# A change to a kernel

A Trainium2 kernel in raw Bass. Each change is traced through the code before it is run; then its result is given, and at the end why.

## The inputs

The reference program's inputs, by name, type and shape:

~~~text
r_bottom_mlp_out: float32 [2048, 128]
ids: int32 [2048, 27]
tbl_0: float32 [1000, 128]
tbl_1: float32 [12500, 128]
tbl_2: float32 [1000, 128]
tbl_3: float32 [1000, 128]
tbl_4: float32 [125000, 128]
tbl_5: float32 [1000, 128]
tbl_6: float32 [1250, 128]
tbl_7: float32 [1250, 128]
tbl_8: float32 [1000, 128]
tbl_9: float32 [1250, 128]
tbl_10: float32 [1000, 128]
tbl_11: float32 [12500, 128]
tbl_12: float32 [1000, 128]
tbl_13: float32 [12500, 128]
tbl_14: float32 [1000, 128]
tbl_15: float32 [1250, 128]
tbl_16: float32 [1250, 128]
tbl_17: float32 [1000, 128]
tbl_18: float32 [1000, 128]
tbl_19: float32 [12500, 128]
tbl_20: float32 [1250, 128]
tbl_21: float32 [1250, 128]
tbl_22: float32 [1250, 128]
tbl_23: float32 [12500, 128]
tbl_24: float32 [1000, 128]
tbl_25: float32 [1250, 128]
tbl_26: float32 [1000, 128]
W_top1: float32 [607, 512]
b_top1: float32 [512]
W_top2: float32 [512, 256]
b_top2: float32 [256]
W_top3: float32 [256, 1]
~~~

## The kernel

This version passes the check below.

~~~python
import concourse.bass as bass
from concourse import mybir
from contextlib import ExitStack
BATCH, FEATURES, D = 2048, 27, 128
SMALL_VOCAB = 1000
ONEHOT_TABLES = 11
HALF, TILE = 256, 128
HALVES = BATCH // HALF
FIRST, LAST = 0, HALVES - 1
PAD = 32
GROUP = 4
J = HALF // GROUP
PG = FEATURES - 1
PAIRS = FEATURES * PG // 2
CHUNKS = 3
TRIOS = 8
TRIO_AT = tuple(CHUNKS * u * (u + 1) // 2 for u in range(TRIOS + 1))
REST = 17
CHUNK = TRIO_AT[TRIOS] + REST
H1, H2 = 512, 256
HIGH, LOW = 0, 1
def is_half(i, h):
    return isinstance(i, int) and i == h
def slots(vocabs):
    onehot = [f for f in range(FEATURES) if vocabs[f] == SMALL_VOCAB][:ONEHOT_TABLES]
    gathered = [f for f in range(FEATURES) if f not in onehot]
    return gathered, onehot
def rest_reads():
    at = TRIO_AT[TRIOS]
    return [(0, at, PG - 2, 0, 17), (1, at, PG - 2, 17, 25), (1, at + 8, PG - 1, 0, 9), (2, at, PG - 1, 9, 26)]
def pair_of(c, p):
    for u in range(TRIOS):
        if TRIO_AT[u] <= p < TRIO_AT[u + 1]:
            n, r = CHUNKS * u + c, p - TRIO_AT[u]
            return (n, r) if r <= n else None
    for rc, at, n, a, b in rest_reads():
        if rc == c and at <= p < at + b - a:
            return n, a + p - at
def pair_row(order, n, r):
    a, b = max(order[n + 1], order[r]), min(order[n + 1], order[r])
    return D + a * (a - 1) // 2 + b
def dlrm_tower(nc, bottom, ids, ids_onehot, tables, w_bottom_a, w_pairs, w_bottom_b, b1, w2, b2, w3, scratch, out):
    fp32, fp32r, i32 = mybir.dt.float32, mybir.dt.float32r, mybir.dt.int32
    ALU = mybir.AluOpType
    ACT = mybir.ActivationFunctionType
    gathered, onehot = slots([t.shape[0] for t in tables])
    NG, NO = len(gathered), len(onehot)
    VB = 8
    VP = SMALL_VOCAB // VB
    VP_A = VP // 16 * 16
    FQ = 4
    TQ = (NG + FQ - 1) // FQ
    RAWS = 5
    units = [tuple(range(q, min(q + 2, NO))) for q in range(0, NO, 2)]
    VS = 2
    parts = [(n, v0) for n in range(len(units)) for v0 in range(0, VB, VS)]
    ID_SLOTS = 3
    HOT_SLOTS = 4
    assert len(units) == 6 and len(parts) % HOT_SLOTS == 0 and TQ == 4 and VP <= 128
    plan = ([("hot", 0), ("hot", 1), ("tile", 0, 0), ("hot", 2), ("tile", 0, 1), ("hot", 3), ("tile", 0, 2), ("hot", 4),
             ("tile", 0, 3), ("hot", 5)] + [("tile", 1, u) for u in range(TQ)])
    BUILDS = len(plan)
    BUILD_BANKS, GRAM_BANKS = 2, 4
    banks = [use[1] % BUILD_BANKS if use[0] == "hot" else
             BUILD_BANKS + use[2] % GRAM_BANKS if use[1] == 0 else (use[2] + len(units)) % BUILD_BANKS for use in plan]
    def bank_slots(u):
        return range(u * FQ, min((u + 1) * FQ, NG))
    def nth(*use):
        return plan.index(use)
    HOTS = len(parts)
    HOTS_INSIDE = HOTS - len(units)
    def parts_of(n):
        return [a for a in range(HOTS) if parts[a][0] == n]
    def ends_unit(a):
        return a == parts_of(parts[a][0])[-1]
    def inside_before(a):
        return len([b for b in range(a) if not ends_unit(b)])
    EARLY = 2
    JT = TILE // GROUP
    DUO = GROUP // 2
    STRIP = DUO * PAD
    GB = JT // 4
    GRAMS = 4
    GM = STRIP + DUO * FEATURES - 1
    EB = JT // 2
    GR = (GROUP - 1) * PAD + PG
    M1, M2 = H1 // 128, H2 // 128
    PAIR_READS = TRIOS + len(rest_reads())
    DENSE = M1 + M2 + 1
    def use_1(i, m):
        return m
    def use_2(i, m):
        return use_1(i, M1 + m)
    def use_y(i):
        return use_1(i, M1 + M2)
    ctx = ExitStack()
    with ctx:
        def sb(name, shape, dt):
            return ctx.enter_context(nc.sbuf_tensor(name, shape, dt))
        def sem(name):
            return ctx.enter_context(nc.semaphore(name))
        KIB = 1024
        arena_at = (nc.sbuf_base + 31) // 32 * 32
        arena = sb("arena", [128, 20 * KIB // 4], fp32)
        weight_arena_at = (nc.sbuf_base + 31) // 32 * 32
        weight_arena = sb("weight_arena", [128, 14 * KIB // 4], fp32)
        def in_arena(name, shape, dt, at):
            return nc.alloc_sbuf_tensor_at(name, shape, dt, offset=arena_at + at)
        def in_weight_arena(name, shape, dt, at):
            return nc.alloc_sbuf_tensor_at(name, shape, dt, offset=weight_arena_at + at)
        raw = in_arena("raw", [128, RAWS, VB * D], fp32, 0)
        gram = in_arena("gram", [GM, 2, DUO, PG, JT], fp32, 0)
        gram_end = in_arena("gram_end", [GR, 2, PG, JT], fp32, 0)
        packed = in_arena("packed", [CHUNKS * JT, GROUP, CHUNK], fp32, 13 * KIB // 2)
        pairX = in_arena("pairX", [CHUNK, 2 * GROUP, CHUNKS, JT], fp32, 13 * KIB)
        h2 = in_arena("h2", [128, M2, HALF], fp32, 16 * KIB)
        y = in_arena("y", [1, HALF], fp32, 18 * KIB)
        w1p_raw = in_weight_arena("w1p_raw", [CHUNK, 3, H1], fp32, 0)
        w1b_raw = in_weight_arena("w1b_raw", [128, H1], fp32, 6 * KIB)
        w1b_more = in_weight_arena("w1b_more", [128, H1], fp32, 12 * KIB)
        pairT = in_weight_arena("pairT", [CHUNK, 2, 2 * GROUP, CHUNKS, JT], fp32r, 0)
        h1 = in_weight_arena("h1", [128, M1, HALF], fp32, 6 * KIB)
        embT = sb("embT", [128, HALF, FEATURES], fp32)
        rows = sb("rows", [128, 2, NG * D], fp32)
        idx = sb("idx", [128, BATCH // TILE, FEATURES], i32)
        table = sb("table", [128, NO, 2, VB * D], fp32r)
        id_raw = sb("id_raw", [128, ID_SLOTS, 2, HALF], i32)
        hot = sb("hot", [128, HOT_SLOTS, VS, 2, HALF], fp32r)
        vocab_i = sb("vocab_i", [128, VB], i32)
        vocab = sb("vocab", [128, VB], fp32)
        ident = sb("ident", [128, 128], fp32)
        bot = sb("bot", [128, HALF], fp32)
        botT = sb("botT", [128, 2, HALF], fp32r)
        w1p = sb("w1p", [CHUNK, 2, 3, H1], fp32r)
        w1b = sb("w1b", [128, 2, H1], fp32r)
        w2s = sb("w2s", [128, M1, H2], fp32)
        w3s = sb("w3s", [128, M2], fp32)
        b1s = sb("b1s", [128, M1], fp32)
        b2s = sb("b2s", [128, M2], fp32)
        ps_build = [ctx.enter_context(nc.psum_tensor(f"ps_build{i}", [128, 512], fp32)) for i in range(BUILD_BANKS)]
        ps_gram = [ctx.enter_context(nc.psum_tensor(f"ps_gram{i}", [128, 1024], fp32)) for i in range(2)]
        ps_dense = [ctx.enter_context(nc.psum_tensor(f"ps_dense{i}", [128, 512], fp32)) for i in range(2)]
        consts_made = sem("consts_made")
        weights_in = sem("weights_in")
        idx_in = [sem(f"idx_in{s}") for s in range(2)]
        rows_in = [[sem(f"rows_in{t}_{u}") for u in range(TQ)] for t in range(2)]
        raw_in = [sem(f"raw_in{s}") for s in range(RAWS)]
        id_in = [sem(f"id_in{s}") for s in range(ID_SLOTS)]
        bot_in = sem("bot_in")
        gram_out = sem("gram_out")
        pairs_in = sem("pairs_in")
        table_high = sem("table_high")
        table_low = sem("table_low")
        w1b_added = sem("w1b_added")
        weights_high = sem("weights_high")
        weights_low = sem("weights_low")
        loads_begun = sem("loads_begun")
        gathers_begun = sem("gathers_begun")
        hot_made = sem("hot_made")
        hot_used = sem("hot_used")
        built = sem("built")
        emb_done = sem("emb_done")
        grammed = [sem(f"grammed{b}") for b in range(2)]
        gram_dve = sem("gram_dve")
        gram_act = sem("gram_act")
        densed = sem("densed")
        bot_high = sem("bot_high")
        bot_low = sem("bot_low")
        pair_high = sem("pair_high")
        pair_low = sem("pair_low")
        h1_made = sem("h1_made")
        dense_act = sem("dense_act")
        laid = sem("laid")
        backed = sem("backed")
        pack_dve = sem("pack_dve")
        pack_act = sem("pack_act")
        dve_step = sem("dve_step")
        id_shifted = sem("id_shifted")
        out_done = sem("out_done")
        WEIGHT_LOADS = 7
        TILE_OUT = 16 * GROUP
        def gram_piece(t, b):
            src = gram_banks[b][0:GM, 0:GB * DUO * PG].rearrange("p (g c) -> p c g", g=GB)
            return gram[:, t].rearrange("p k n j -> p (k n) j")[:, :, b * GB:(b + 1) * GB], src
        def end_piece(t, b):
            src = gram_banks[2 * t + b][0:GR, 0:EB * PG].rearrange("p (g n) -> p n g", n=PG)
            return gram_end[:, t, :, b * EB:(b + 1) * EB], src
        gram_banks = [b[:, h * 512:(h + 1) * 512] for b in ps_gram for h in (0, 1)]
        end_banks = [*ps_dense, gram_banks[2], gram_banks[3], *ps_build, gram_banks[0]]
        laid_banks = [[gram_banks[2], gram_banks[3], gram_banks[0]], [*ps_build, gram_banks[0]]]
        back_bank = gram_banks[1]
        def build_at(s):
            return (ps_build + gram_banks)[banks[s]]
        def dense_at(i, w):
            return end_banks[w] if is_half(i, LAST) else ps_dense[w % 2]
        def laid_at(t, u):
            bank = laid_banks[t][u // 4]
            return bank[:, u % 4 * 128:(u % 4 + 1) * 128].rearrange("p (k r) -> p k r", k=GROUP)
        def pack_trio(t, u):
            n = TRIO_AT[u + 1] - TRIO_AT[u]
            return packed[:, :, TRIO_AT[u]:TRIO_AT[u + 1]], laid_at(t, u)[0:CHUNKS * JT, :, 0:n]
        def pack_rest(t, s):
            c, at, n, a, b = rest_reads()[s]
            part = slice(c * JT, (c + 1) * JT)
            return packed[part, :, at:at + b - a], laid_at(t, TRIOS + (n - (PG - 2) != c))[part, :, a:b]
        def pairs_back(t):
            return back_bank[0:CHUNK, 0:GROUP * CHUNKS * JT].rearrange("p (k c j) -> p k c j", k=GROUP, c=CHUNKS)
        def tile_groups(t):
            return slice(t * GROUP, (t + 1) * GROUP)
        block = ctx.enter_context(nc.Block())
        @block.sync
        def _(sp):
            def load_idx(s, t0, t1):
                src = ids.rearrange("(t p) f -> p t f", p=TILE)
                sp.dma_start(idx[:, t0:t1, :], src[:, t0:t1, :]).then_inc(idx_in[s], 16)
            def load_ids(at, n):
                unit = units[n]
                src = ids_onehot[unit[0]:unit[-1] + 1, bass.ds(at, HALF)]
                s = n % ID_SLOTS
                sp.dma_start(id_raw[:, s, 0:len(unit), :],
                             src.unsqueeze(0).broadcast_to([128, len(unit), HALF])).then_inc(id_in[s], 16)
            def load_bottom(at):
                sp.dma_start(bot[:, :], bottom[:, bass.ds(at, HALF)]).then_inc(bot_in, 16)
            def load_table(q):
                src = tables[onehot[q]].rearrange("(p v) d -> p (v d)", v=VB)
                sp.dma_start(raw[0:VP_A, q % RAWS, :], src[0:VP_A, :]).then_inc(raw_in[q % RAWS], 16)
                sp.dma_start(raw[VP_A:VP, q % RAWS, :], src[VP_A:VP, :]).then_inc(raw_in[q % RAWS], 16)
            def store(i, at):
                sp.wait_ge(dense_act, (M2 + 1) * (i + 1))
                sp.sem_inc(loads_begun, 1)
                sp.dma_start(out[bass.ds(at, HALF), :].rearrange("b o -> o b"), y[:, :]).then_inc(out_done, 16)
            def next_ids(i, m, at, n):
                sp.wait_ge(hot_made, HOTS * i + parts_of(m)[-1] + 1)
                sp.sem_inc(loads_begun, 1)
                load_ids(at, n)
            def next_bottom(i, at):
                sp.wait_ge(bot_low, i)
                sp.sem_inc(loads_begun, 1)
                load_bottom(at)
            def write_gram(i, t):
                sp.wait_ge(gram_dve, GRAMS * i + 2 * (t + 1))
                sp.wait_ge(gram_act, GRAMS * i + 2 * (t + 1))
                sp.sem_inc(loads_begun, 1)
                for k in range(GROUP):
                    row = k // DUO * STRIP + k % DUO * FEATURES
                    src = gram[row:row + PG, t, k % DUO, :, :].rearrange("p n j -> p (n j)")
                    sp.dma_start(scratch[t * GROUP + k, :, :, :].rearrange("r n j -> r (n j)"), src).then_inc(gram_out, 16)
            def read_pairs(i):
                sp.wait_ge(gram_out, TILE_OUT * 2 * (i + 1))
                sp.sem_inc(loads_begun, 1)
                for u in range(TRIOS):
                    p, n = TRIO_AT[u], TRIO_AT[u + 1] - TRIO_AT[u]
                    src = scratch[:, 0:n, CHUNKS * u:CHUNKS * (u + 1), :].rearrange("g r n j -> r g (n j)")
                    sp.dma_start(pairX[p:p + n].rearrange("p g c j -> p g (c j)"), src).then_inc(pairs_in, 16)
                for c, p, n, a, b in rest_reads():
                    sp.dma_start(pairX[p:p + b - a, :, c, :],
                                 scratch[:, a:b, n, :].rearrange("g r j -> r g j")).then_inc(pairs_in, 16)
            def half(i, at, more=True):
                next_ids(i, 0, at, 3)
                write_gram(i - 1, 1)
                next_ids(i, 1, at, 4)
                read_pairs(i - 1)
                next_ids(i, 2, at, 5)
                if more:
                    next_ids(i, 3, at + HALF, 0)
                next_bottom(i, at)
                if more:
                    next_ids(i, 4, at + HALF, 1)
                    next_ids(i, 5, at + HALF, 2)
                    write_gram(i, 0)
                store(i - 1, at - HALF)
            load_idx(0, 0, 1)
            load_ids(0, 0)
            load_table(0)
            load_ids(0, 1)
            load_table(1)
            load_table(2)
            load_ids(0, 2)
            load_table(3)
            load_idx(1, 1, BATCH // TILE)
            load_table(4)
            for q in range(RAWS, NO):
                sp.wait_ge(table_low, q - RAWS + 1)
                sp.sem_inc(loads_begun, 1)
                load_table(q)
                if q == 6:
                    next_ids(0, 0, 0, 3)
                if q == 8:
                    next_ids(0, 1, 0, 4)
                if q == 9:
                    next_ids(0, 2, 0, 5)
            load_bottom(0)
            next_ids(0, 3, HALF, 0)
            next_ids(0, 4, HALF, 1)
            next_ids(0, 5, HALF, 2)
            write_gram(0, 0)
            half(1, HALF)
            with sp.Fori(2, LAST) as i:
                half(i, sp.snap(i * HALF))
            half(LAST, LAST * HALF, False)
            store(LAST, LAST * HALF)
            sp.wait_ge(out_done, 16 * HALVES)
        @block.gpsimd
        def _(pool):
            nc.gpsimd.iota(vocab_i[:, :], pattern=[[1, VB]], base=0, channel_multiplier=VB).then_inc(consts_made, 1)
            nc.gpsimd.memset(ident[:, :], 0.0).then_inc(consts_made, 1)
            pool.wait_ge(consts_made, 2)
            nc.gpsimd.affine_select(out=ident[:, :], in_=ident[:, :], compare_op=ALU.not_equal, fill=1.0, base=0,
                                    pattern=[[-1, 128]], channel_multiplier=1).then_inc(consts_made, 1)
            def gather(i, t):
                for u in range(TQ):
                    if i > 0:
                        pool.wait_ge(built, BUILDS * (i - 1) + nth("tile", t, u) + 1)
                    pool.sem_inc(gathers_begun, 1)
                    for s in bank_slots(u):
                        f = gathered[s]
                        nc.gpsimd.indirect_dma_start(
                            rows[:, t, s * D:(s + 1) * D], None, tables[f],
                            bass.IndirectOffsetOnAxis(idx[:, 2 * i + t, f:f + 1], 0)).then_inc(rows_in[t][u], 16)
            pool.wait_ge(idx_in[0], 16)
            gather(0, 0)
            pool.wait_ge(idx_in[1], 16)
            gather(0, 1)
            for i in range(1, HALVES):
                for t in range(2):
                    gather(i, t)
        @block.vector
        def _(dve):
            def low_part(dst, whole, high):
                return nc.vector.tensor_tensor(dst, whole, high.bitcast(fp32), ALU.subtract)
            def split_table(q):
                dve.wait_ge(table_high, q + 1)
                low_part(table[0:VP, q, LOW, :], raw[0:VP, q % RAWS, :], table[0:VP, q, HIGH, :]).then_inc(table_low, 1)
            def make_hot(i, a):
                n, v0 = parts[a]
                w = len(units[n])
                shifted = id_raw[0:VP, n % ID_SLOTS, 0:w, :].bitcast(fp32)
                if v0 == 0:
                    s = n % ID_SLOTS
                    per_half = len(range(s, len(units), ID_SLOTS))
                    dve.wait_ge(id_in[s], 16 * (per_half * i + n // ID_SLOTS + 1))
                    nc.vector.tensor_scalar(shifted, id_raw[0:VP, n % ID_SLOTS, 0:w, :], vocab[0:VP, 0:1], None,
                                            ALU.subtract).then_inc(id_shifted, 1)
                    dve.wait_ge(id_shifted, len(units) * i + n + 1)
                if a >= HOT_SLOTS or not is_half(i, FIRST):
                    h, used = (i, a - HOT_SLOTS) if a >= HOT_SLOTS else (i - 1, a - HOT_SLOTS + HOTS)
                    if ends_unit(used):
                        dve.wait_ge(built, BUILDS * h + nth("hot", parts[used][0]) + 1)
                    else:
                        dve.wait_ge(hot_used, HOTS_INSIDE * h + inside_before(used) + 1)
                for v in range(VS):
                    last = nc.vector.tensor_scalar(hot[0:VP, a % HOT_SLOTS, v, 0:w, :], shifted, float(v0 + v), None,
                                                   ALU.is_equal)
                last.then_inc(hot_made, 1)
            def empty_gram(i, t):
                if t == 0 and not is_half(i, FIRST):
                    dve.wait_ge(gram_out, TILE_OUT * 2 * i)
                if is_half(i, LAST):
                    dve.wait_ge(grammed[0], GRAMS * LAST + t + 1)
                    nc.vector.tensor_copy(*end_piece(t, 0)).then_inc(gram_dve, 1)
                else:
                    for n in range(2):
                        dve.wait_ge(grammed[0], GRAMS * i + 2 * t + n + 1)
                        nc.vector.tensor_copy(*gram_piece(t, 2 * n + 0)).then_inc(gram_dve, 1)
            def bottom_low(i):
                dve.wait_ge(bot_high, i + 1)
                low_part(botT[:, LOW, :], bot[:, :], botT[:, HIGH, :]).then_inc(bot_low, 1)
            def pairs_low(i, t):
                dve.wait_ge(pair_high, 2 * i + t + 1)
                g = tile_groups(t)
                whole = pairs_back(t) if is_half(i, LAST) else pairX[:, g]
                low_part(pairT[:, LOW, g], whole, pairT[:, HIGH, g]).then_inc(pair_low, 1)
            def pack(t):
                dve.wait_ge(laid, 3 * t + 1)
                for u in range(0, TRIOS // 2):
                    nc.vector.tensor_copy(*pack_trio(t, u))
                dve.wait_ge(laid, 3 * t + 3)
                nc.vector.tensor_copy(*pack_rest(t, 1))
                nc.vector.tensor_copy(*pack_rest(t, 2)).then_inc(pack_dve, 1)
            def add_w1b():
                dve.wait_ge(weights_in, 16 * WEIGHT_LOADS)
                nc.vector.tensor_tensor(w1b_raw[:, :], w1b_raw[:, :], w1b_more[:, :], ALU.add).then_inc(w1b_added, 1)
            def split_weights():
                dve.wait_ge(weights_high, 1)
                low_part(w1p[:, LOW, :, :], w1p_raw[:, :, :], w1p[:, HIGH, :, :]).then_inc(weights_low, 1)
                dve.wait_ge(weights_high, 2)
                low_part(w1b[:, LOW, :], w1b_raw[:, :], w1b[:, HIGH, :]).then_inc(weights_low, 1)
            def half(i, more=True):
                for a in range(HOT_SLOTS, HOTS):
                    make_hot(i, a)
                    if a == HOT_SLOTS + 1:
                        bottom_low(i - 1)
                    if is_half(i, FIRST + 1) and a == HOTS - 4:
                        add_w1b()
                if is_half(i, FIRST + 1):
                    split_weights()
                for t in range(2):
                    pairs_low(i - 1, t)
                if more:
                    grams(i)
            def grams(i):
                for t in range(2):
                    empty_gram(i, t)
                    make_hot(i + 1, 2 * t)
                    make_hot(i + 1, 2 * t + 1)
            dve.wait_ge(consts_made, 1)
            nc.vector.tensor_copy(vocab[:, :], vocab_i[:, :]).then_inc(dve_step, 1)
            dve.wait_ge(dve_step, 1)
            for n, unit in enumerate(units):
                for a in parts_of(n):
                    make_hot(FIRST, a)
                for q in unit:
                    split_table(q)
            grams(FIRST)
            half(1)
            with dve.Fori(2, LAST) as i:
                half(i)
            half(LAST, False)
            empty_gram(LAST, 0)
            pack(0)
            pairs_low(LAST, 0)
            bottom_low(LAST)
            empty_gram(LAST, 1)
            pack(1)
            pairs_low(LAST, 1)
        @block.scalar
        def _(act):
            def load_weights():
                for dst, src in ((w1b_raw[:, :], w_bottom_a), (w1b_more[:, :], w_bottom_b),
                                 (w1p_raw[:, :, :], w_pairs.rearrange("(c p) h -> p c h", c=CHUNKS)),
                                 (w2s[:, :, :], w2.rearrange("(c p) h -> p c h", p=128)),
                                 (w3s[:, :], w3), (b1s[:, :], b1), (b2s[:, :], b2)):
                    act.dma_start(dst, src).then_inc(weights_in, 16)
            def split_table(q):
                act.wait_ge(raw_in[q % RAWS], 32 * (q // RAWS + 1))
                nc.scalar.copy(table[0:VP, q, HIGH, :], raw[0:VP, q % RAWS, :]).then_inc(table_high, 1)
            def split_weights(n):
                if n == 1:
                    act.wait_ge(weights_in, 16 * WEIGHT_LOADS)
                    nc.scalar.copy(w1p[:, HIGH, :, :], w1p_raw[:, :, :]).then_inc(weights_high, 1)
                if n == 3:
                    act.wait_ge(w1b_added, 1)
                    nc.scalar.copy(w1b[:, HIGH, :], w1b_raw[:, :]).then_inc(weights_high, 1)
                if n == 4:
                    act.wait_ge(weights_low, 2)
            def emb_hot(i, p):
                s = nth("hot", p)
                act.wait_ge(built, BUILDS * i + s + 1)
                n = len(units[p])
                src = build_at(s)[:, 0:n * HALF].rearrange("p (q b) -> p b q", q=n)
                f = NG + units[p][0]
                nc.scalar.copy(embT[:, :, f:f + n], src).then_inc(emb_done, 1)
            def emb_tile(i, t, u):
                s = nth("tile", t, u)
                n = len(bank_slots(u))
                act.wait_ge(built, BUILDS * i + s + 1)
                src = build_at(s)[:, 0:n * 128].rearrange("p (f b) -> p b f", f=n)
                nc.scalar.copy(embT[:, t * TILE:(t + 1) * TILE, u * FQ:u * FQ + n], src).then_inc(emb_done, 1)
            def empty_gram(i, t):
                if t == 0 and not is_half(i, FIRST):
                    act.wait_ge(gram_out, TILE_OUT * 2 * i)
                if is_half(i, LAST):
                    act.wait_ge(grammed[1], GRAMS * LAST + t + 1)
                    nc.scalar.copy(*end_piece(t, 1)).then_inc(gram_act, 1)
                else:
                    for n in range(2):
                        act.wait_ge(grammed[1], GRAMS * i + 2 * t + n + 1)
                        nc.scalar.copy(*gram_piece(t, 2 * n + 1)).then_inc(gram_act, 1)
            def bottom_high(i):
                act.wait_ge(bot_in, 16 * (i + 1))
                nc.scalar.copy(botT[:, HIGH, :], bot[:, :]).then_inc(bot_high, 1)
            def pairs_high(i, t):
                g = tile_groups(t)
                if is_half(i, LAST):
                    act.wait_ge(backed, t + 1)
                    whole = pairs_back(t)
                else:
                    act.wait_ge(pairs_in, 16 * PAIR_READS * (i + 1))
                    whole = pairX[:, g]
                nc.scalar.copy(pairT[:, HIGH, g], whole).then_inc(pair_high, 1)
            def pack(t):
                act.wait_ge(laid, 3 * t + 2)
                for u in range(TRIOS // 2, TRIOS):
                    nc.scalar.copy(*pack_trio(t, u))
                act.wait_ge(laid, 3 * t + 3)
                nc.scalar.copy(*pack_rest(t, 0))
                nc.scalar.copy(*pack_rest(t, 3)).then_inc(pack_act, 1)
            def layer1(i, m):
                w = use_1(i, m)
                act.wait_ge(densed, DENSE * i + w + 1)
                bank = dense_at(i, w)[:, 0:HALF]
                nc.scalar.activation(h1[:, m, :], bank, ACT.Relu, bias=b1s[:, m:m + 1]).then_inc(h1_made, 1)
            def layer2(i, m):
                w = use_2(i, m)
                act.wait_ge(densed, DENSE * i + w + 1)
                nc.scalar.activation(h2[:, m, :], dense_at(i, w)[:, 0:HALF], ACT.Relu,
                                     bias=b2s[:, m:m + 1]).then_inc(dense_act, 1)
            def layer3(i):
                w = use_y(i)
                act.wait_ge(densed, DENSE * i + w + 1)
                if not is_half(i, FIRST):
                    act.wait_ge(out_done, 16 * i)
                bank = dense_at(i, w)[0:1, 0:HALF]
                nc.scalar.copy(y[:, :].rearrange("p (t j k) -> p t k j", t=2, k=GROUP),
                               bank.rearrange("p (t k j) -> p t k j", t=2, k=GROUP)).then_inc(dense_act, 1)
            def features(i, dense=None):
                for use in plan[0:BUILDS - TQ + EARLY]:
                    if use[0] == "hot":
                        emb_hot(i, use[1])
                        if is_half(i, FIRST + 1):
                            split_weights(use[1])
                    else:
                        emb_tile(i, use[1], use[2])
                    if use == ("hot", 0) and dense is not None:
                        bottom_high(dense)
            def first_tile(i, dense=None):
                if dense is not None:
                    for t in range(2):
                        pairs_high(dense, t)
                empty_gram(i, 0)
            def second_rows(i, dense=None):
                if dense is not None:
                    layer1(dense, 0)
                    layer1(dense, 1)
                emb_tile(i, 1, 2)
                if dense is not None:
                    layer1(dense, 2)
                    layer1(dense, 3)
                    layer2(dense, 0)
                    layer2(dense, 1)
                if is_half(i, LAST):
                    bottom_high(LAST)
                    pack(0)
                    pairs_high(LAST, 0)
                emb_tile(i, 1, 3)
                if dense is not None:
                    layer3(dense)
            def half(i, dense):
                features(i, dense)
                first_tile(i, dense)
                second_rows(i, dense)
                empty_gram(i, 1)
            for q in range(4):
                split_table(q)
            emb_hot(FIRST, 0)
            split_table(4)
            split_table(5)
            emb_hot(FIRST, 1)
            emb_tile(FIRST, 0, 0)
            split_table(6)
            split_table(7)
            emb_hot(FIRST, 2)
            emb_tile(FIRST, 0, 1)
            split_table(8)
            split_table(9)
            load_weights()
            emb_hot(FIRST, 3)
            emb_tile(FIRST, 0, 2)
            split_table(10)
            emb_hot(FIRST, 4)
            emb_tile(FIRST, 0, 3)
            emb_hot(FIRST, 5)
            for u in range(EARLY):
                emb_tile(FIRST, 1, u)
            first_tile(FIRST)
            second_rows(FIRST)
            empty_gram(FIRST, 1)
            half(1, 0)
            with act.Fori(2, LAST) as i:
                half(i, i - 1)
            half(LAST, LAST - 1)
            pack(1)
            pairs_high(LAST, 1)
            for m in range(M1):
                layer1(LAST, m)
            for m in range(M2):
                layer2(LAST, m)
            layer3(LAST)
        @block.tensor
        def _(pe):
            def build_bank(i, s):
                same = [n for n in range(BUILDS) if banks[n] == banks[s]]
                if s > same[0]:
                    pe.wait_ge(emb_done, BUILDS * i + same[same.index(s) - 1] + 1)
                elif not is_half(i, FIRST):
                    pe.wait_ge(emb_done, BUILDS * (i - 1) + same[-1] + 1)
                    if banks[s] >= BUILD_BANKS:
                        pe.wait_ge(gram_dve, GRAMS * i)
                        pe.wait_ge(gram_act, GRAMS * i)
                return build_at(s)
            def dense_bank(i, w):
                if is_half(i, LAST):
                    if w < 2:
                        pe.wait_ge(dense_act, (M2 + 1) * i - w)
                elif w < 2:
                    if not is_half(i, FIRST):
                        pe.wait_ge(dense_act, (M2 + 1) * i - w)
                elif w < 2 + M1:
                    pe.wait_ge(h1_made, M1 * i + w - 1)
                else:
                    pe.wait_ge(dense_act, (M2 + 1) * i + 1)
                return dense_at(i, w)
            def onehot_unit(i, n):
                s = nth("hot", n)
                bank = build_bank(i, s)
                for a in parts_of(n):
                    v0 = parts[a][1]
                    if is_half(i, FIRST) and v0 == 0:
                        pe.wait_ge(table_low, units[n][-1] + 1)
                    pe.wait_ge(hot_made, HOTS * i + a + 1)
                    for q in range(len(units[n])):
                        for v in range(VS):
                            row = (v0 + v) * D
                            for bits in (HIGH, LOW):
                                last = nc.tensor.matmul(bank[:, q * HALF:(q + 1) * HALF],
                                                        table[0:VP, units[n][q], bits, row:row + D],
                                                        hot[0:VP, a % HOT_SLOTS, v, q, :],
                                                        start=(v0 == v == q == bits == 0),
                                                        stop=(v0 == VB - VS and v == VS - 1 and bits == LOW),
                                                        skip_group_check=True)
                    last.then_inc(built if ends_unit(a) else hot_used, 1)
            def transpose_tile(i, t, u):
                pe.wait_ge(rows_in[t][u], 16 * len(bank_slots(u)) * (i + 1))
                bank = build_bank(i, nth("tile", t, u))
                for f, s in enumerate(bank_slots(u)):
                    last = nc.tensor.transpose(bank[:, f * 128:(f + 1) * 128], rows[:, t, s * D:(s + 1) * D], ident[:, :])
                last.then_inc(built, 1)
            def pair_products(i, t):
                pe.wait_ge(emb_done, BUILDS * i + (BUILDS if t else BUILDS - TQ))
                for b in range(4):
                    if t == 1 and b % 2 == 0:
                        pe.wait_ge(gram_dve, GRAMS * i + b // 2 + 1)
                    if t == 1 and b % 2 == 1:
                        pe.wait_ge(gram_act, GRAMS * i + b // 2 + 1)
                    for g in range(GB):
                        for q in range(2):
                            at = t * TILE + (b * GB + g) * GROUP + q * DUO
                            x = embT[:, at:at + DUO, :]
                            last = nc.tensor.matmul(
                                gram_banks[b][STRIP * q:STRIP * q + GM - STRIP, g * DUO * PG:(g + 1) * DUO * PG],
                                x.rearrange("p k g -> p (k g)")[:, 0:GM - STRIP], x[:, :, 1:FEATURES],
                                start=True, stop=True, tile_position=(0, STRIP * q))
                    last.then_inc(grammed[b % 2], 1)
            def end_products(t):
                pe.wait_ge(emb_done, BUILDS * LAST + (BUILDS if t else BUILDS - TQ))
                for b in range(2):
                    for g in range(EB):
                        for k in range(GROUP):
                            x = embT[:, t * TILE + (b * EB + g) * GROUP + k, :]
                            last = nc.tensor.matmul(gram_banks[2 * t + b][PAD * k:PAD * k + PG, g * PG:(g + 1) * PG],
                                                    x[:, 0:PG], x[:, 1:FEATURES], start=True, stop=True,
                                                    tile_position=(0, PAD * k))
                    last.then_inc(grammed[b], 1)
            def split_product(bank, w, x, first=False, end=False):
                for m, (a, b) in enumerate(((HIGH, HIGH), (HIGH, LOW), (LOW, HIGH))):
                    last = nc.tensor.matmul(bank, w(a), x(b), start=(first and m == 0), stop=(end and m == 2))
                return last
            def layer1_bottom(i, m):
                if m == 0:
                    pe.wait_ge(bot_low, i + 1)
                if m == 0 and is_half(i, FIRST):
                    pe.wait_ge(weights_low, 2)
                split_product(dense_bank(i, use_1(i, m))[:, 0:HALF], lambda a: w1b[:, a, m * 128:(m + 1) * 128],
                              lambda b: botT[:, b, :], first=True)
            def layer1_pairs(i, m):
                if m == 0:
                    pe.wait_ge(pair_low, 2 * (i + 1))
                bank = dense_at(i, use_1(i, m))[:, 0:HALF].rearrange("p (g j) -> p g j", j=JT)
                for c in range(CHUNKS):
                    last = split_product(bank, lambda a: w1p[:, a, c, m * 128:(m + 1) * 128],
                                         lambda b: pairT[:, b, :, c, :], end=(c == CHUNKS - 1))
                last.then_inc(densed, 1)
            def layer2(i, m, chunks=range(M1)):
                w = use_2(i, m)
                bank = dense_bank(i, w) if 0 in chunks else dense_at(i, w)
                cols = slice(m * 128, (m + 1) * 128)
                for c in chunks:
                    if m == 0:
                        pe.wait_ge(h1_made, M1 * i + c + 1)
                    last = nc.tensor.matmul(bank[:, 0:HALF], w2s[:, c, cols], h1[:, c, :], start=(c == 0), stop=(c == M1 - 1))
                if M1 - 1 in chunks:
                    last.then_inc(densed, 1)
            def layer3(i):
                bank = dense_bank(i, use_y(i))
                for c in range(M2):
                    pe.wait_ge(dense_act, (M2 + 1) * i + c + 1)
                    last = nc.tensor.matmul(bank[0:1, 0:HALF], w3s[:, c:c + 1], h2[:, c, :],
                                            start=(c == 0), stop=(c == M2 - 1))
                last.then_inc(densed, 1)
            def relayout(t):
                pe.wait_ge(gram_dve, GRAMS * LAST + t + 1)
                pe.wait_ge(gram_act, GRAMS * LAST + t + 1)
                for b in range(3):
                    for u in range(4 * b, min(4 * (b + 1), TRIOS + 2)):
                        n = CHUNKS * u if u < TRIOS else PG - 2 - (u - TRIOS)
                        rows_u = gram_end[:, t, n:min(n + CHUNKS, PG), :].rearrange("p n j -> p (n j)")
                        m = rows_u.shape[1]
                        last = nc.tensor.transpose(laid_banks[t][b][0:m, u % 4 * 128:u % 4 * 128 + GR], rows_u,
                                                   ident[0:GR, 0:GR])
                    last.then_inc(laid, 1)
            def pairs_home(t):
                pe.wait_ge(pack_dve, t + 1)
                pe.wait_ge(pack_act, t + 1)
                if t == 1:
                    pe.wait_ge(pair_low, 2 * LAST + 1)
                m = CHUNKS * JT
                for k in range(GROUP):
                    last = nc.tensor.transpose(back_bank[0:CHUNK, k * m:(k + 1) * m], packed[:, k, :], ident[0:m, 0:m])
                last.then_inc(backed, 1)
            def features(i):
                for use in plan[0:BUILDS - TQ + EARLY]:
                    if use[0] == "hot":
                        onehot_unit(i, use[1])
                    else:
                        transpose_tile(i, use[1], use[2])
            def first_tile(i):
                if is_half(i, LAST):
                    end_products(0)
                else:
                    pair_products(i, 0)
            def second_rows(i, dense=None):
                if dense is not None:
                    for m in (0, 1):
                        layer1_bottom(dense, m)
                        layer1_pairs(dense, m)
                transpose_tile(i, 1, 2)
                if dense is not None:
                    for m in (2, 3):
                        layer1_bottom(dense, m)
                        layer1_pairs(dense, m)
                    for m in range(M2):
                        layer2(dense, m)
                if is_half(i, LAST):
                    relayout(0)
                    pairs_home(0)
                transpose_tile(i, 1, 3)
                if dense is not None:
                    layer3(dense)
            def second_tile(i):
                if is_half(i, LAST):
                    end_products(1)
                else:
                    pair_products(i, 1)
            def half(i, dense):
                features(i)
                first_tile(i)
                second_rows(i, dense)
                second_tile(i)
            pe.wait_ge(consts_made, 3)
            features(FIRST)
            first_tile(FIRST)
            second_rows(FIRST)
            second_tile(FIRST)
            half(1, 0)
            with pe.Fori(2, LAST) as i:
                half(i, i - 1)
            half(LAST, LAST - 1)
            layer1_bottom(LAST, 0)
            layer1_bottom(LAST, 1)
            relayout(1)
            layer1_bottom(LAST, 2)
            layer1_bottom(LAST, 3)
            pairs_home(1)
            for m in range(M1):
                layer1_pairs(LAST, m)
            for chunks in (range(M1 - 1), [M1 - 1]):
                for m in range(M2):
                    layer2(LAST, m, chunks)
            layer3(LAST)
def kernel(**inputs):
    import numpy as _np
    import concourse.bacc as _bacc
    from concourse import mybir as _mybir
    from concourse.bass_utils import run_bass_kernel_spmd as _run
    nc = _bacc.Bacc("TRN2", target_bir_lowering=False, num_devices=1, dynamic_dma_scratch_size=4096)
    tables = [_np.asarray(inputs[f"tbl_{f}"]) for f in range(FEATURES)]
    ids = _np.asarray(inputs["ids"])
    w1 = _np.asarray(inputs["W_top1"])
    gathered, onehot = slots([t.shape[0] for t in tables])
    bottom = _np.asarray(inputs["r_bottom_mlp_out"])
    by_tile = bottom.reshape(2 * HALVES, TILE // GROUP, GROUP, D).transpose(3, 0, 2, 1).reshape(D, BATCH)
    w_pairs = _np.zeros((3, CHUNK, H1), w1.dtype)
    for c in range(CHUNKS):
        for p in range(CHUNK):
            if pair_of(c, p) is not None:
                w_pairs[c, p] = w1[pair_row(gathered + onehot, *pair_of(c, p))]
    layouts = {
        "bottom": by_tile,
        "ids": ids,
        "ids_onehot": ids[:, onehot].T,
        "w_bottom_a": w1[0:D],
        "w_pairs": w_pairs.reshape(3 * CHUNK, H1),
        "w_bottom_b": w1[D + PAIRS:],
        "b1": _np.asarray(inputs["b_top1"]).reshape(H1 // 128, 128).T,
        "w2": _np.asarray(inputs["W_top2"]),
        "b2": _np.asarray(inputs["b_top2"]).reshape(H2 // 128, 128).T,
        "w3": _np.asarray(inputs["W_top3"]).reshape(H2 // 128, 128).T,
    }
    arrays, args = {}, {}
    def operand(name, a):
        a = _np.ascontiguousarray(a)
        arrays[name + "_dram"] = a
        return nc.dram_tensor(name + "_dram", a.shape, _mybir.dt.from_np(a.dtype), kind="ExternalInput").ap()
    for name, a in layouts.items():
        args[name] = operand(name, a)
    args["tables"] = [operand(f"tbl_{f}", t) for f, t in enumerate(tables)]
    args["scratch"] = nc.dram_tensor("gram_dram", (2 * GROUP, PG, PG, TILE // GROUP), _mybir.dt.float32, kind="Internal").ap()
    args["out"] = nc.dram_tensor("y_dram", (BATCH, 1), _mybir.dt.float32, kind="ExternalOutput").ap()
    dlrm_tower(nc, **args)
    r = _run(nc, [arrays], core_ids=[0])
    return r.results[0]["y_dram"]
~~~

## The check

Each version is built for the chip and then run in the instruction-level simulator with its race detector on. The run must end, and the outputs must be finite and agree with the reference within bounds. A version can fail by a data race, a semaphore race, a deadlock, NaN or inf, wrong values, a read of memory that it has not written, or a refusal by the build. The simulator fills memory that was never written with NaN and refuses most reads of bytes that still belong to an earlier tile.

## Change 1, to the kernel above

~~~diff
--- before.py
+++ after.py
@@ -120,6 +120,8 @@
         w1b_more = in_weight_arena("w1b_more", [128, H1], fp32, 12 * KIB)
         pairT = in_weight_arena("pairT", [CHUNK, 2, 2 * GROUP, CHUNKS, JT], fp32r, 0)
         h1 = in_weight_arena("h1", [128, M1, HALF], fp32, 6 * KIB)
+        h1_parts = in_weight_arena("h1_parts", [128, 2, M1, HALF], fp32r, 6 * KIB)
+        w2_raw = in_weight_arena("w2_raw", [128, M1, H2], fp32, 8 * KIB)
         embT = sb("embT", [128, HALF, FEATURES], fp32)
         rows = sb("rows", [128, 2, NG * D], fp32)
         idx = sb("idx", [128, BATCH // TILE, FEATURES], i32)
@@ -133,7 +135,7 @@
         botT = sb("botT", [128, 2, HALF], fp32r)
         w1p = sb("w1p", [CHUNK, 2, 3, H1], fp32r)
         w1b = sb("w1b", [128, 2, H1], fp32r)
-        w2s = sb("w2s", [128, M1, H2], fp32)
+        w2s = sb("w2s", [128, 2, M1, H2], fp32r)
         w3s = sb("w3s", [128, M2], fp32)
         b1s = sb("b1s", [128, M1], fp32)
         b2s = sb("b2s", [128, M2], fp32)
@@ -169,6 +171,8 @@
         pair_high = sem("pair_high")
         pair_low = sem("pair_low")
         h1_made = sem("h1_made")
+        h1_high = sem("h1_high")
+        h1_low = sem("h1_low")
         dense_act = sem("dense_act")
         laid = sem("laid")
         backed = sem("backed")
@@ -385,6 +389,11 @@
                 low_part(w1p[:, LOW, :, :], w1p_raw[:, :, :], w1p[:, HIGH, :, :]).then_inc(weights_low, 1)
                 dve.wait_ge(weights_high, 2)
                 low_part(w1b[:, LOW, :], w1b_raw[:, :], w1b[:, HIGH, :]).then_inc(weights_low, 1)
+                dve.wait_ge(weights_high, 3)
+                low_part(w2s[:, LOW, :, :], w2_raw[:, :, :], w2s[:, HIGH, :, :]).then_inc(weights_low, 1)
+            def layer1_low(i, m):
+                dve.wait_ge(h1_high, M1 * i + m + 1)
+                low_part(h1_parts[:, LOW, m, :], h1[:, m, :], h1_parts[:, HIGH, m, :]).then_inc(h1_low, 1)
             def half(i, more=True):
                 for a in range(HOT_SLOTS, HOTS):
                     make_hot(i, a)
@@ -397,12 +406,15 @@
                 for t in range(2):
                     pairs_low(i - 1, t)
                 if more:
-                    grams(i)
-            def grams(i):
+                    grams(i, i - 1)
+            def grams(i, dense=None):
                 for t in range(2):
                     empty_gram(i, t)
-                    make_hot(i + 1, 2 * t)
-                    make_hot(i + 1, 2 * t + 1)
+                    for a in (2 * t, 2 * t + 1):
+                        if t == 0 and dense is not None:
+                            layer1_low(dense, 2 * a)
+                            layer1_low(dense, 2 * a + 1)
+                        make_hot(i + 1, a)
             dve.wait_ge(consts_made, 1)
             nc.vector.tensor_copy(vocab[:, :], vocab_i[:, :]).then_inc(dve_step, 1)
             dve.wait_ge(dve_step, 1)
@@ -417,18 +429,22 @@
                 half(i)
             half(LAST, False)
             empty_gram(LAST, 0)
+            for m in range(M1):
+                layer1_low(LAST - 1, m)
             pack(0)
             pairs_low(LAST, 0)
             bottom_low(LAST)
             empty_gram(LAST, 1)
             pack(1)
             pairs_low(LAST, 1)
+            for m in range(M1):
+                layer1_low(LAST, m)
         @block.scalar
         def _(act):
             def load_weights():
                 for dst, src in ((w1b_raw[:, :], w_bottom_a), (w1b_more[:, :], w_bottom_b),
                                  (w1p_raw[:, :, :], w_pairs.rearrange("(c p) h -> p c h", c=CHUNKS)),
-                                 (w2s[:, :, :], w2.rearrange("(c p) h -> p c h", p=128)),
+                                 (w2_raw[:, :, :], w2.rearrange("(c p) h -> p c h", p=128)),
                                  (w3s[:, :], w3), (b1s[:, :], b1), (b2s[:, :], b2)):
                     act.dma_start(dst, src).then_inc(weights_in, 16)
             def split_table(q):
@@ -441,8 +457,9 @@
                 if n == 3:
                     act.wait_ge(w1b_added, 1)
                     nc.scalar.copy(w1b[:, HIGH, :], w1b_raw[:, :]).then_inc(weights_high, 1)
+                    nc.scalar.copy(w2s[:, HIGH, :, :], w2_raw[:, :, :]).then_inc(weights_high, 1)
                 if n == 4:
-                    act.wait_ge(weights_low, 2)
+                    act.wait_ge(weights_low, 3)
             def emb_hot(i, p):
                 s = nth("hot", p)
                 act.wait_ge(built, BUILDS * i + s + 1)
@@ -490,6 +507,8 @@
                 act.wait_ge(densed, DENSE * i + w + 1)
                 bank = dense_at(i, w)[:, 0:HALF]
                 nc.scalar.activation(h1[:, m, :], bank, ACT.Relu, bias=b1s[:, m:m + 1]).then_inc(h1_made, 1)
+                act.wait_ge(h1_made, M1 * i + m + 1)
+                nc.scalar.copy(h1_parts[:, HIGH, m, :], h1[:, m, :]).then_inc(h1_high, 1)
             def layer2(i, m):
                 w = use_2(i, m)
                 act.wait_ge(densed, DENSE * i + w + 1)
@@ -526,20 +545,20 @@
                 if dense is not None:
                     layer1(dense, 2)
                     layer1(dense, 3)
-                    layer2(dense, 0)
-                    layer2(dense, 1)
                 if is_half(i, LAST):
                     bottom_high(LAST)
                     pack(0)
                     pairs_high(LAST, 0)
                 emb_tile(i, 1, 3)
                 if dense is not None:
-                    layer3(dense)
+                    layer2(dense, 0)
+                    layer2(dense, 1)
             def half(i, dense):
                 features(i, dense)
                 first_tile(i, dense)
                 second_rows(i, dense)
                 empty_gram(i, 1)
+                layer3(dense)
             for q in range(4):
                 split_table(q)
             emb_hot(FIRST, 0)
@@ -659,7 +678,7 @@
                 if m == 0:
                     pe.wait_ge(bot_low, i + 1)
                 if m == 0 and is_half(i, FIRST):
-                    pe.wait_ge(weights_low, 2)
+                    pe.wait_ge(weights_low, 3)
                 split_product(dense_bank(i, use_1(i, m))[:, 0:HALF], lambda a: w1b[:, a, m * 128:(m + 1) * 128],
                               lambda b: botT[:, b, :], first=True)
             def layer1_pairs(i, m):
@@ -676,8 +695,9 @@
                 cols = slice(m * 128, (m + 1) * 128)
                 for c in chunks:
                     if m == 0:
-                        pe.wait_ge(h1_made, M1 * i + c + 1)
-                    last = nc.tensor.matmul(bank[:, 0:HALF], w2s[:, c, cols], h1[:, c, :], start=(c == 0), stop=(c == M1 - 1))
+                        pe.wait_ge(h1_low, M1 * i + c + 1)
+                    last = split_product(bank[:, 0:HALF], lambda a: w2s[:, a, c, cols], lambda b: h1_parts[:, b, c, :],
+                                         first=(c == 0), end=(c == M1 - 1))
                 if M1 - 1 in chunks:
                     last.then_inc(densed, 1)
             def layer3(i):
@@ -728,14 +748,13 @@
                     for m in (2, 3):
                         layer1_bottom(dense, m)
                         layer1_pairs(dense, m)
-                    for m in range(M2):
-                        layer2(dense, m)
                 if is_half(i, LAST):
                     relayout(0)
                     pairs_home(0)
                 transpose_tile(i, 1, 3)
                 if dense is not None:
-                    layer3(dense)
+                    for m in range(M2):
+                        layer2(dense, m)
             def second_tile(i):
                 if is_half(i, LAST):
                     end_products(1)
@@ -746,6 +765,7 @@
                 first_tile(i)
                 second_rows(i, dense)
                 second_tile(i)
+                layer3(dense)
             pe.wait_ge(consts_made, 3)
             features(FIRST)
             first_tile(FIRST)
~~~

### Trace

1. Hunks in order.
- Arena: new `h1_parts` [128, 2, 4, 256] fp32r at 6 KiB and `w2_raw` [128, 4, 256] fp32 at 8 KiB. `h1` stays at 6 KiB.
- `w2s` becomes [128, 2, 4, 256] fp32r.
- New semaphores `h1_high` and `h1_low`.
- Vector: a third weight split, `layer1_low`, its calls inside `grams`, and two loops in the last half.
- Scalar: the w2 load goes to `w2_raw`; a copy makes `w2s` HIGH; the wait becomes `weights_low` 3; `layer1` copies `h1` to `h1_parts` HIGH; `layer2` moves behind `emb_tile(i, 1, 3)` and `layer3` behind `empty_gram(i, 1)`.
- Tensor: `weights_low` 3; `layer2` uses three products per chunk and waits on `h1_low`; `layer2` and `layer3` move later.

2. Space. Bytes per partition: arena 20480, weight arena 14336, embT 27648, rows 16384, idx 1728, table 90112, id_raw 6144, hot 16384, vocab pair 64, ident 512, bot 1024, botT 2048, w1p 12288, w1b 4096, w2s 8192, small vectors about 96. The sum is 221536. The Trainium skill gives 224 KiB = 229376 active; the kernel sets a DMA scratch of 4096, leaving 225280. About 3.7 KiB remain, barring an unseen reservation.

3. Weight arena spans. `w1p_raw` is 125 partitions × 6144 B, at 0 to 6 KiB. `w1b_raw` is 6 to 8, `w2_raw` 8 to 12 and `w1b_more` 12 to 14. The three loads do not overlap. `pairT` is 0 to 6, `h1` 6 to 10 and `h1_parts` 6 to 14, so nothing passes the arena's end.

4. Are the raw weights still needed when `h1` is first written? ACT's first `layer1(0, 0)` comes in half 1 after `features(1, 0)`, where `act.wait_ge(weights_low, 3)` stands at n = 4. Vector's third increment follows its read of `w2_raw` and needs `weights_high` 3, ACT's own copy. Both readers are finished by then. `add_w1b` has finished with `w1b_more` too.

5. Does that wait close a cycle? ACT reaches it after `emb_hot(1, 4)`. Vector needs to reach `split_weights` after parts 4 to 23. Part 23 reuses the slot of part 19, which ends unit 4, and waits for hot 4 to be built. The tensor engine builds hot 4 in bank 0 once hot 2 was emptied, earlier on ACT. The third copy sits at n = 3, before n = 4. Vector therefore gets through.

6. Order of the moved work in half 1, dense 0. PE: `layer1` m = 0, 1, tile (1,2), m = 2, 3, tile (1,3), `layer2`, `pair_products(1, 1)`, `layer3`. ACT: `layer1` 0, 1, emb_tile (1,2), `layer1` 2, 3, emb_tile (1,3), `layer2`, `empty_gram(1, 1)`, `layer3`. Vector: `empty_gram(1, 0)`, low 0 and 1, `make_hot(2, 0)`, low 2 and 3, `make_hot(2, 1)`, `empty_gram(1, 1)`. `layer2` on PE waits for `h1_low` 1 to 4; Vector supplies them before it needs tile 1 grams. The next half's unit 0 ids are loaded by SP after hot_made of unit 3 in this half, already reached. There is no circular wait. Half 4 repeats this with `h1_low` 13 to 16 for dense 3.

7. Banks. Use 4 waits `h1_made` 4i+3, so m = 2 has left bank 0; use 5 waits 4i+4. Use 6 waits `dense_act` 3i+1. In the next half use 0 waits 3i (with the next i), which is the `layer3` evacuation. The order layer2, layer2, layer3 on ACT is kept, so the counts still name the same events. A `start` flag is set only for c = 0, first product, and in the last half the two m groups sit in separate banks, `ps_build[0]` and `ps_build[1]`.

8. Last half. Vector runs `empty_gram(7, 0)`, low for half 6 (h1_high 25 to 28), then `pack(0)`. ACT makes those highs before its own `pack(0)`, and PE makes the layer 1 products before `relayout(0)`. `layer1_bottom(7, 0)` waits `dense_act` 21, the `layer3(6)` count; m = 1 waits 20. In the tail Vector finishes `pairs_low(7, 1)`, then lows 29 to 32; PE's split `layer2` waits for each c with m = 0 and reuses it for m = 1. No wait is short of increments.

9. Reuse of h1 storage. ACT writes `h1` of dense i+1 only after `densed` of that half, whose matmul follows `layer2(i)` on PE. The skill says matmuls complete in program order. PE's `layer2(i)` had waited for `h1_low`, so Vector was done also. No race.

10. Contents: `h1` [128, 4, 256] starts at 6 KiB and `h1_parts[:, HIGH]` also starts at 6 KiB, with the same strides: 256 × 4 B per m. Is HIGH a separate copy? For m = 0 both cover bytes 6144 to 7167; for m = 3, 9216 to 10239. They are the same bytes.

`nc.scalar.copy(h1_parts[:, HIGH, m, :], h1[:, m, :])` therefore rounds h1 in place. Ordering is sound, through `act.wait_ge(h1_made, M1 * i + m + 1)`. But the unrounded value is gone when Vector, after `h1_high`, runs `low_part(h1_parts[:, LOW, m, :], h1[:, m, :], h1_parts[:, HIGH, m, :])`. Both inputs are the same bytes, so the difference is exactly 0 for every m and half.

11. Consequence. The three products become high·high + w2 high·0 + w2 low·high. w2 keeps its full value, h1 only its fp32r rounding. This is finite and ordered, and it affects every output. Bottom, pairs and tables all keep a real low part, and the earlier layer 2 ran in plain fp32, so the kernel is built around near-fp32 accuracy. The Trainium skill does not state the width of fp32r, and the check's bounds are not printed.

12. Other operands. `w2s[:, a, c, cols]` is [128, 128] and `h1_parts[:, b, c, :]` is [128, 256], both fp32r, written by copy or subtract with fp32r outputs. Output 256 columns fit a bank. Vector subtract has two SBUF inputs starting at partition 0, so no quadrant mismatch. `h2` and `y` writes in later positions stay behind `densed` and `out_done`; SP's `store(i-1)` waits `dense_act` 3i, reached at the end of half i without needing SP again.

13. Weighing. Waits, banks and space close. The certain fault is the alias in step 10: the low part of h1 is always zero, so layer 2 loses the correction the change was adding. Whether that passes depends on fp32r rounding against unseen bounds. The forecast is wrong values, with a pass as the main alternative.

Verdict before the run: it gives wrong values (chance of passing: 35 in 100).

### Result

The version read memory that it had not written, or went out of bounds.

~~~text
RuntimeError: Attempt to read data for sbuf tensor h1_60 (id: 19) accessed memory that's potentially conflicting with
  - h1_parts_61 (line 110, 
~~~

## Trying a fix

Step 10 found this overlap. The message's `h1_60` is `h1`, whose bytes `h1_parts_61` also claims through HIGH at 6 KiB; its 110 is the allocation line inside `in_weight_arena`. `h1` needs other bytes; `h2`'s are idle then, once `y` moves out.

~~~diff
--- before.py
+++ after.py
@@ -102,5 +102,5 @@
         KIB = 1024
         arena_at = (nc.sbuf_base + 31) // 32 * 32
-        arena = sb("arena", [128, 20 * KIB // 4], fp32)
+        arena = sb("arena", [128, 21 * KIB // 4], fp32)
         weight_arena_at = (nc.sbuf_base + 31) // 32 * 32
         weight_arena = sb("weight_arena", [128, 14 * KIB // 4], fp32)
@@ -115,10 +115,10 @@
         pairX = in_arena("pairX", [CHUNK, 2 * GROUP, CHUNKS, JT], fp32, 13 * KIB)
         h2 = in_arena("h2", [128, M2, HALF], fp32, 16 * KIB)
-        y = in_arena("y", [1, HALF], fp32, 18 * KIB)
+        y = in_arena("y", [1, HALF], fp32, 20 * KIB)
         w1p_raw = in_weight_arena("w1p_raw", [CHUNK, 3, H1], fp32, 0)
         w1b_raw = in_weight_arena("w1b_raw", [128, H1], fp32, 6 * KIB)
         w1b_more = in_weight_arena("w1b_more", [128, H1], fp32, 12 * KIB)
         pairT = in_weight_arena("pairT", [CHUNK, 2, 2 * GROUP, CHUNKS, JT], fp32r, 0)
-        h1 = in_weight_arena("h1", [128, M1, HALF], fp32, 6 * KIB)
+        h1 = in_arena("h1", [128, M1, HALF], fp32, 16 * KIB)
         h1_parts = in_weight_arena("h1_parts", [128, 2, M1, HALF], fp32r, 6 * KIB)
         w2_raw = in_weight_arena("w2_raw", [128, M1, H2], fp32, 8 * KIB)
~~~

`h1` at 16 to 20 KiB keeps its whole value for `layer1_low`. `h2` overwrites it only after `densed`, behind all four `h1_low` counts; the next `h1` write follows `layer3`'s reads of `h2` through a later `densed`. `y` moves to 20 KiB, so its store cannot meet `h1`. Space grows by 1024 to 222560 bytes of 225280. The main risk is an ordering fault that the first stop hid. Chance of passing: 85 in 100.

The patched version passed the check.

The pass confirms that `h1` on bytes apart from `h1_parts` clears the refusal in the simulator; the patched version was not run on a chip. The patch cures the fault and keeps the whole change. It costs 1024 bytes and ties `h1` to `h2`'s storage, which existing waits already order. Its 4 KiB take not just `h2`'s bytes but also `y`'s old ones and a KiB that only `raw` had used, for the table loads at the start. A separate `y` tensor would serve as well as the larger arena.

## Why change 1 failed

The rule rests on the check's text and the message together: most reads through one tensor's name are refused when another tensor's data lies in those bytes. Before the change, `h1` was the last name written on its bytes of the weight arena, after the last reads of the raw weights, and its readers used that name.

A chip would be harmed: by the code, Vector subtracts identical bytes, so the low part is zero and layer 2 loses that correction. Whether the outputs would leave the bounds was not run.

The trace in hindsight. Step 10 had the cause. Step 13 went wrong: it ranked "wrong values, with a pass as the main alternative", assuming that the simulator would carry the aliased read through to an output. The likely refused read is `low_part(h1_parts[:, LOW, m, :], h1[:, m, :], ...)` for m = 0 of half 0, before layer 2 computes anything. The refusal comes first whatever the fp32r width or the bounds, so the 35 per cent for a pass had no basis.

Step 3 gave both spans, 6 to 10 and 6 to 14, but asked only about the raw loads and the arena's end. It also wrote "The three loads" where it had listed four, which does not overlap either. The passing kernel also overlays `h1` on `w1b_raw`, but there the old name has had its last read before the new name is written. The patched version relies on the same rule for `h1` and `h2`.

Step 2's total holds if the three small vectors take 32 bytes each; their contents alone are 32 bytes in all. The trace named no second fault, and the pass of the patched version showed none.

To carry over. When a change adds a tensor at a hand-chosen offset, compare its byte span with every tensor still live, and look for a read under the old name after a write under the new one. This simulator refuses most such reads, where the old name was not written again in between, before any question of accuracy arises.
